# A change to a kernel

A Trainium2 kernel in raw Bass. Each change is traced through the code before it is run; then its result is given, and at the end why.

## The inputs

The reference program's inputs, by name, type and shape:

~~~text
x: float32 [64, 32, 256]
cond_2048: float32 [64, 256]
L0_cond_W_ih: float32 [256, 768]
L0_cond_W_hh: float32 [256, 768]
L0_cond_b_ih: float32 [768]
L0_cond_b_hh: float32 [768]
L0_attn_Wq: float32 [2048, 256]
L0_attn_Wk: float32 [2048, 256]
L0_attn_Wv: float32 [2048, 256]
L0_attn_Wo: float32 [256, 2048]
L0_attn_gq: float32 [128]
L0_attn_gk: float32 [128]
L0_cond2_b: float32 [256]
L0_ffn_w_gate: float32 [1024, 256]
L0_ffn_w_up: float32 [1024, 256]
L0_ffn_w_down: float32 [256, 1024]
L0_ffn_ln_weight: float32 [1024]
L1_cond_W_emb: float32 [256, 512]
L1_cond_b_emb: float32 [512]
L1_cond_g_norm: float32 [256]
L1_cond_W_qkv: float32 [256, 768]
L1_cond_g_q: float32 [16]
L1_cond_g_k: float32 [16]
L1_cond_W_out: float32 [256, 256]
L1_attn_gamma: float32 [256]
L1_attn_Wq: float32 [256, 2048]
L1_attn_Wkv: float32 [256, 256]
L1_attn_Wo: float32 [2048, 256]
L1_ffn_w_fc: float32 [1024, 256]
L1_ffn_w_proj: float32 [256, 1024]
~~~

## The kernel

This version passes the check below. Parts that the changes do not touch are left out, as marked.

~~~python
from contextlib import ExitStack
import numpy as np
import concourse.bass as bass
from concourse import mybir
F32 = mybir.dt.float32
BF16 = mybir.dt.bfloat16
I32 = mybir.dt.int32
ALU = mybir.AluOpType
ACT = mybir.ActivationFunctionType
AX = mybir.AxisListType
P = 128
B, T, D = 64, 32, 256
# ... lines 13 to 15 left out
F = 1024
KF = F // P
GB = P // T
NA = 8
# ... lines 20 to 22 left out
GA = TA // P
# ... lines 24 to 51 left out
        self.sem, self.per_trip, self.n = sem, per_trip, 0
# ... lines 53 to 61 left out
def layers(nc, io, out):
    with ExitStack() as ctx:
# ... lines 64 to 84 left out
        work = sb("work", [P, 13312])
# ... lines 86 to 93 left out
        down_q = ffn_mem[:, 2 * F:3 * F].bitcast(BF16).rearrange("p (k n) -> p k n", k=KF)
        ln_row = ffn_mem[:, 3 * F:4 * F]
        fc_t = ffn_mem[:, 0:2 * F].rearrange("p (k n) -> p k n", k=KD)
        proj_t = ffn_mem[:, 2 * F:4 * F].rearrange("p (k n) -> p k n", k=KF)
# ... lines 98 to 103 left out
        def bank(b):
            return psum[:, b, :]
# ... lines 106 to 136 left out
        late = W5_PARTS[-1][0]
# ... lines 138 to 144 left out
        def w5_piece(q):
            return gru_mem[:, (q - late) * PC:(q - late + 1) * PC] if q >= late else w5[:, q * PC:(q + 1) * PC]
# ... lines 147 to 174 left out
        def hidden_bufs(area):
            return (area[:, 0:1024], area[:, 1024:2048], area[:, 2048:2560].bitcast(BF16),
                    area[:, 2560:3072].bitcast(BF16).rearrange("p (f n) -> p f n", f=KF), area[:, 3072:4096])
# ... lines 178 to 194 left out
        c_qk = work[:, 1024:2048].rearrange("p (g n) -> p g n", g=GA)
        c_sq = work[:, 2048:3072].rearrange("p (g n) -> p g n", g=GA)
# ... lines 197 to 221 left out
        h2_t = h_all[:, 0].rearrange("p b t -> p (b t)").rearrange("p (f n) -> p f n", f=KF)
# ... lines 223 to 225 left out
        relu = states[:, 1024:1536].rearrange("p (u n) -> p u n", u=2)
# ... lines 227 to 248 left out
                                      ("cand_on", 1), ("cand_in", 2), ("carry_on", 2)))
        proj_sum, proj_kept, pick_sum, ss_kept, ss_turned, ms_on, r_on, s_sum, at_on, z_on, e_on, pt_on, p_on, p2_on, \
            pv_sum, ot_on = \
            (tally(n, k) for n, k in (
                ("proj_sum", TILES), ("proj_kept", TILES), ("pick_sum", PAIRS), ("ss_kept", 1), ("ss_turned", 1),
                ("ms_on", 1), ("r_on", 1), ("s_sum", PAIRS), ("at_on", 1),
                ("z_on", 1), ("e_on", 1), ("pt_on", 1), ("p_on", 1), ("p2_on", 1), ("pv_sum", PAIRS), ("ot_on", PAIRS)))
        rms_step = tally("rms_step", 10)
        soft_step, gain_on = tally("soft_step", 7), tally("gain_on", 0)
        wo_sum, x1_on, x1_turned, xt_on, conv_on, y_turned, ytok_on, yq_on, yq_turned, yqt_on, gu_sum, sil_on, hid_on, \
            hss_on, hidw_on, hms_on, hr_on, hq_on, hq_turned, hqt_on, down_sum, x2_on, ffn_step = \
            (tally(n, k) for n, k in (
                ("wo_sum", GA), ("x1_on", GA), ("x1_turned", 1), ("xt_on", 1), ("conv_on", 2 * T), ("y_turned", 1),
                ("ytok_on", 1), ("yq_on", 1), ("yq_turned", 1), ("yqt_on", 1), ("gu_sum", 4 * GA), ("sil_on", 2 * GA),
                ("hid_on", 2 * GA), ("hss_on", GA), ("hidw_on", GA), ("hms_on", GA), ("hr_on", GA), ("hq_on", GA),
                ("hq_turned", GA), ("hqt_on", GA), ("down_sum", GA), ("x2_on", GA), ("ffn_step", 5)))
        hid_step = tally("hid_step", 10)
        wa_in, wb_in, w_out_in, xc_in, xr_in, y_out = (sem(n) for n in ("wa_in", "wb_in", "w_out_in", "xc_in", "xr_in", "y_out"))
        pads_on, w_out_on = tally("pads_on", 0), tally("w_out_on", 0)
        xs_on, xms_on, xr_on, xn_on, xn_turned, xnt_on, cqkv_sum, cqkv_kept, csq_on, cqn_on, \
            cturned, ct_on, cs_sum, cz_on, ce_on, cpt_on, cp_on, cpv_sum, co_on, cw_sum, lv_on, lr_on, lb_on, xl_on = \
            (tally(n, k) for n, k in (
                ("xs_on", GA), ("xms_on", 1), ("xr_on", 1), ("xn_on", 1), ("xn_turned", 1), ("xnt_on", 1),
                ("cqkv_sum", 3), ("cqkv_kept", 3), ("csq_on", GA), ("cqn_on", GA), ("cturned", GA),
                ("ct_on", GA), ("cs_sum", GA), ("cz_on", GA), ("ce_on", GA), ("cpt_on", GA), ("cp_on", GA),
                ("cpv_sum", GA), ("co_on", GA), ("cw_sum", GA), ("lv_on", 1), ("lr_on", 1), ("lb_on", 1),
                ("xl_on", 1)))
        xl_turned, xlt_on, kv_sum, kr_on, v1_on, qh_sum, q_on, sc_sum, z1_on, e1_on, p1_on, pv1_sum, o1_on, \
            wo1_sum, x3_on = \
            (tally(n, k) for n, k in (
                ("xl_turned", 1), ("xlt_on", 1), ("kv_sum", 2), ("kr_on", 1), ("v1_on", 1), ("qh_sum", H), ("q_on", H),
                ("sc_sum", GA), ("z1_on", GA), ("e1_on", GA), ("p1_on", GA), ("pv1_sum", BA),
                ("o1_on", BA), ("wo1_sum", GA), ("x3_on", GA)))
        x3_turned, xt2_on, conv2_on, fc_sum, relu_on, h2_on, res_on, pj_sum, y_on = \
            (tally(n, k) for n, k in (
                ("x3_turned", 1), ("xt2_on", 1), ("conv2_on", 2 * T), ("fc_sum", KF), ("relu_on", KF), ("h2_on", KF),
                ("res_on", 1), ("pj_sum", 1), ("y_on", 1)))
        c_step, r_step = tally("c_step", 26), tally("r_step", 11)
        block = ctx.enter_context(nc.Block())
        def x1_of(c):
            return x1 if c % 2 else x1_late
        def hid_bufs(c):
            return hid_of[isinstance(c, int) and c == NA - 1]
        def o1_of(c):
            return o1_first if isinstance(c, int) and c == 0 else o1_t
        def rows_of(c):
            return first_rows if isinstance(c, int) and c == 0 else x_c
        def ffn1(c):
            if isinstance(c, int) and c == NA - 1:
                return x_c, *(work[:, j * 512:(j + 1) * 512].rearrange("p (k n) -> p k n", k=KD) for j in range(2))
            return x3_buf, x3_t, y3_homes[c % 2]
        def fc_out(c, f):
            return bank(f % 2)[:, 0:TA] if c >= NA - 2 else bank(6 + f % 2)[:, 0:TA]
        def wo_out(c, g):
            return bank(g)[:, 0:D] if isinstance(c, int) and c == NA - 1 else bank(3)[:, g * D:(g + 1) * D]
        def row_bank(c):
            return 2 if isinstance(c, int) and c == 0 else 4
        def cqk_bank(c, g):
            return 3 - g if isinstance(c, int) and c == 0 else 5
        def cv_out(c, g):
# ... lines 309 to 316 stand in the diff
            return 5 if isinstance(c, int) and c == 0 else 7
        def wo1_bank(g):
            return 3 if g else 5
        def cs_bank(g):
            return 5 - g
        HN, RZ, IN = (slice(a * P, b * P) for a, b in ((0, 1), (1, 3), (3, 4)))
        def of_half(j):
            return slice(j * B, (j + 1) * B)
        @block.sync
        def _(sp):
            for dst, src in ((bias_f, "gru_bias"), (pick_f, "bias_pick")):
                sp.dma_start(dst, io[src]).then_inc(bias_in, 16)
            for dst, src in ((w_ih, io["W_ih"]), (x_steps[:, :, 0:4 * B], io["x_steps"][:, :, 0:4 * B])):
                sp.dma_start(dst, src).then_inc(gru_in, 16)
            sp.dma_start(w5[:, 0:PC], io["w5"][:, 0:PC]).then_inc(w5_first_in, 16)
            sp.dma_start(w5[:, PC:], io["w5"][:, PC:]).then_inc(w5_in, 16)
            sp.dma_start(x_steps[:, :, 4 * B:], io["x_steps"][:, :, 4 * B:])\
                .then_inc(steps_in, 16)
            for dst, src in ((trig[:], "trig"), (cols[:, 0:12], "cols"), (ln_row, "ln_row"),
                             (kmask[:], "kmask"), (shrink_tab[:], "shrinks")):
                sp.dma_start(dst, io[src]).then_inc(const_in, 16)
            sp.dma_start(w_big[:, 2, :], io["Wv"]).then_inc(wv_in, 16)
            for j, src in enumerate(("Wq", "Wk")):
                sp.dma_start(w_big[:, j, :], io[src]).then_inc(wqk_in, 16)
            sp.dma_start(w_big[:, 3, :], io["Wo"]).then_inc(wo_in, 16)
            def store_values(pair):
                for n in range(V_TILES):
                    sp.wait_ge(v_kept.sem, V_TILES * pair + n + 1)
                    for s in range(2):
                        sp.dma_start(v_dram[:, bass.ds(2 * pair + s, 1), n * 512:(n + 1) * 512],
                                     v_stage[s * B:(s + 1) * B, n % 2, :].unsqueeze(1)).then_inc(v_out[n % 2], 16)
            def store_w5(n):
                begin, end = W5_PARTS[n]
                if n:
                    sp.wait_ge(w5_out, 16 * n)
                sp.wait_ge(w5_on.sem, end)
                sp.dma_start(w5_dram[:, begin * PC:end * PC], gru_mem[:, 0:(end - begin) * PC] if begin == late else
                             w5[:, begin * PC:end * PC]).then_inc(w5_out, 16)
            def load_values(unit, chunk, u):
                sp.dma_start(v_tok, v_by_group[:, bass.ds(chunk * GA, GA), u * HU * HD:(u + 1) * HU * HD])\
                    .then_inc(v_in, 16)
            with sp.Fori(0, 10) as pair:
                store_values(pair)
            store_w5(0)
            with sp.Fori(0, 4) as before:
                store_values(before + 10)
            store_w5(1)
            store_values(T // 2 - 2)
            sp.wait_ge(h_on.sem, T)
            sp.wait_ge(h_kept.sem, T)
            for j, src in enumerate(("w_gate", "w_up", "w_down")):
                if j == 2:
                    sp.wait_ge(shr_err.sem, GROUPS)
                sp.dma_start(raw[j], io[src]).then_inc(raw_in, 16)
            store_values(T // 2 - 1)
            for j in range(2):
                sp.wait_ge(v_out[j], 16 * T * V_TILES // 2)
            load_values(0, 0, 0)
            sp.dma_start(w_emb[:], io["W_emb"]).then_inc(emb_in, 16)
            sp.dma_start(x_in_buf, io["x_tok"][:, 0:GA, :]).then_inc(x_in, 16)
# ... lines 377 to 448 left out
        def _(pe):
# ... lines 450 to 510 left out
            def qk_tiles(i, u, tiles):
                for n in tiles:
                    index, s, pair = (2 * i + u) * TILES + n, n % 2, n // 2
                    if not (isinstance(index, int) and index < 2):
# ... lines 515 to 523 left out
            def square_sums(unit, pair):
                pe.wait_ge(proj_kept.sem, unit * TILES + 2 * pair + 2)
                if pair == 0 and not (isinstance(unit, int) and unit == 0):
# ... lines 527 to 573 left out
            def down_turn(c, g):
# ... lines 575 to 579 left out
                for f in range(KF):
                    mm = pe.transpose(bank_bf(6)[:, f * P:(f + 1) * P], hid_q[:, f * P:(f + 1) * P], ident_bf[:])
                mm.then_inc(hq_turned.sem, 1)
            def down(c, g):
# ... lines 584 to 588 left out
                for f in range(KF):
                    mm = pe.matmul(bank(7)[:, 0:D], hq_t[:, f, :], down_q[:, f, :], start=(f == 0), stop=(f == KF - 1))
# ... lines 591 to 683 left out
            def last_chunk(i):
# ... lines 685 to 737 left out
                pe.wait_ge(cqkv_kept.sem, GA)
# ... lines 739 to 745 left out
                pe.wait_ge(cqkv_kept.sem, 3)
# ... lines 747 to 755 left out
            def turn_w5(tiles):
                for n in tiles:
# ... lines 758 to 762 left out
            def cond_qk(c, g):
                if g == 0 and not (isinstance(c, int) and c < 2):
                    pe.wait_ge(x3_on.sem, GA * (c - 2) + 1)
                for k in range(KD):
                    mm = pe.matmul(bank(cqk_bank(c, g)), xn_t[:, k, g * P:(g + 1) * P], w_qkv[:, k, 0:2 * D],
# ... lines 768 to 775 left out
            def cond_turn(c, g):
# ... lines 777 to 779 left out
                for n in range(2 * KD):
                    mm = pe.transpose(bank(4)[:, n * P:(n + 1) * P], c_qk[:, g, n * P:(n + 1) * P], ident[:])
# ... lines 782 to 844 left out
            def fc(c, tiles=range(KF)):
                if 0 in tiles:
# ... lines 847 to 849 left out
                for f in tiles:
                    if f >= 2:
                        pe.wait_ge(relu_on.sem, KF * c + f - 1)
# ... lines 853 to 864 left out
            def turn_rows(c):
                pe.wait_ge(xn_on.sem, c + 1)
                if not (isinstance(c, int) and c == 0):
                    pe.wait_ge(cz_on.sem, GA * c)
                channels_first(bank(row_bank(c)), xn).then_inc(xn_turned.sem, 1)
            def pj(c, groups):
                if 0 in groups:
                    pe.wait_ge(h2_on.sem, KF * c + KF)
                for g in groups:
                    for f in range(KF):
                        mm = pe.matmul(pj_out(c, g), h2_t[:, f, g * P:(g + 1) * P], proj_t[:, f, :],
                                       start=(f == 0), stop=(f == KF - 1))
                    if isinstance(c, int) and c == NA - 1:
                        mm.then_inc(pj_sum.sem, 1)
                if GA - 1 in groups and not (isinstance(c, int) and c == NA - 1):
                    mm.then_inc(pj_sum.sem, 1)
            def chunk1(i, cond, rot, ffn, prep, late):
                ci, ni = i + 1, i - 1
                begun = isinstance(i, int) and i == 0
                e = NA - 1
                if isinstance(i, int) and i == 1:
# ... lines 886 to 903 left out
                if cond:
                    pe.wait_ge(cqkv_kept.sem, 3 * ci + 1)
# ... lines 906 to 924 left out
                elif rot:
                    for h in range(2, 10, 2):
                        q_heads(i, range(h, h + 2))
                        if late:
                            fc(ni - 1, range(h - 2, h))
                if cond:
                    pe.wait_ge(cqkv_kept.sem, 3 * ci + 3)
# ... lines 932 to 950 left out
                else:
# ... lines 952 to 964 left out
                    if late:
# ... lines 966 to 968 left out
                    if late and cond:
# ... lines 970 to 973 left out
                if cond:
                    if late:
# ... lines 976 to 1032 left out
        def _(act):
# ... lines 1034 to 1065 left out
            def squares(n):
                act.wait_ge(rest_on.sem, n + 1)
                lower, upper = w5_tmp[n % NG][:, 0:HALF, :], w5_tmp[n % NG][:, HALF:GROUP, :]
                act.activation(lower, lower, ACT.Square)
                act.activation(upper, upper, ACT.Square, bias=less_col[:]).then_inc(sq_on.sem, 1)
# ... lines 1071 to 1099 left out
            def keep_qk(unit, tiles):
                for n in tiles:
                    index, s, pair = unit * TILES + n, n % 2, n // 2
                    act.wait_ge(proj_sum.sem, index + 1)
                    if isinstance(unit, int) and unit == 0:
# ... lines 1105 to 1116 left out
                    if not (isinstance(unit, int) and unit == 0 and pair < 2):
                        act.wait_ge(pick_sum.sem, unit * PAIRS + pair - 1)
                    act.activation(sq[:, pair % 2 * 2 + s, :], bank(n % 2), ACT.Square).then_inc(proj_kept.sem, 1)
            def rest_squares(n):
                act.wait_ge(rest_set.sem, n + 1)
                rest_sq.raised_by(act.activation(rest_tmp[n % 2], rest_tmp[n % 2], ACT.Square))
# ... lines 1123 to 1128 left out
            def keep_means(unit):
                act.wait_ge(ss_turned.sem, unit + 1)
                if not (isinstance(unit, int) and unit == 0):
# ... lines 1132 to 1135 left out
            def spread_probs(unit):
                act.wait_ge(pt_on.sem, unit + 1)
                if isinstance(unit, int) and unit == 0:
# ... lines 1139 to 1148 left out
            def keep_outputs(unit, u, tiles):
                for n in tiles:
# ... lines 1151 to 1161 left out
            def hidden_squares(c, g):
# ... lines 1163 to 1166 left out
                act.activation(junk, hid, ACT.Square, accum_out=h_ss).then_inc(hss_on.sem, 1)
# ... lines 1168 to 1258 left out
                row_squares(0)
                keep_qk(v, (7,))
                act.wait_ge(wo_sum.sem, GA * i)
                keep_outputs(u, 0, range(PAIRS))
                keep_sums(v)
                keep_means(v)
                scale_rows(0)
                exps(v)
                keep_y(c)
                keep_cond_qk(0, 0, 1)
                spread_probs(v)
                keep_cond_qk(0, 1, 2)
                keep_outputs(v, 1, range(PAIRS))
                keep_yq(c)
                silu(c, 0)
                keep_cond_turned(0, 0)
                silu(c, 1)
                hidden_squares(c, 0)
                keep_cond_turned(0, 1)
                silu(c, 2)
                cond_exps(0, 0)
                act.wait_ge(pads_on.sem, 2)
                keep_cond_v(0)
                keep_x1(i)
                silu(c, 3)
                cond_exps(0, 1)
                spread_cond_probs(0, 0)
                hidden_squares(c, 1)
                keep_hidden(c, 0)
                row_squares(1)
                keep_cond_outputs(0, 0)
                spread_cond_probs(0, 1)
                keep_hidden(c, 1)
                keep_cond_outputs(0, 1)
                scale_rows(1)
                apply_norm(0)
            def keep_w5(tiles):
                for n in tiles:
                    act.wait_ge(w5_turned.sem, n + 1)
                    src = bank(n % 2).rearrange("p (j n) -> p j n", j=4)
                    if n < 4:
                        dst = fc_t[:, :, 2 * n * P:(2 * n + 2) * P].rearrange("p k (o n) -> p o k n", o=2)
                        src = src.rearrange("p (o k) n -> p o k n", o=2)
                    else:
                        o, f0 = (n - 4) // 2, 4 * (n % 2)
                        dst = proj_t[:, f0:f0 + 4, o * P:(o + 1) * P]
                    w5_kept.raised_by(act.activation(dst, src, ACT.Copy))
            def row_squares(c):
                act.wait_ge(xc_in, 16 * c + 16)
                for g in range(GA):
                    if not (isinstance(c, int) and c == 0 and g == 0):
                        act.wait_ge(xs_on.sem, GA * c + g)
                    act.activation(square_junk, rows_of(c)[:, g, :], ACT.Square, scale=float(D ** -0.5),
                                   accum_out=x_ms[:, g:g + 1]).then_inc(xs_on.sem, 1)
            def scale_rows(c):
                act.wait_ge(xr_on.sem, c + 1)
                if not (isinstance(c, int) and c == 0):
                    act.wait_ge(xn_turned.sem, c)
                for g in range(GA):
                    ins = act.activation(xn[:, g, :], rows_of(c)[:, g, :], ACT.Copy, scale=x_rms[:, g:g + 1])
# ... lines 1319 to 1324 stand in the diff
                for g in range(GA):
                    by_pair = cv_out(c, g).rearrange("p (h s d) -> p h s d", s=2, d=CD)
                    for s in range(2):
                        ins = act.activation(c_v[:, g, s::2, s * CD:(s + 1) * CD], by_pair[:, :, s, :], ACT.Copy)
                ins.then_inc(cqkv_kept.sem, 1)
            def keep_cond_turned(c, g):
                act.wait_ge(cturned.sem, GA * c + g + 1)
                act.activation(c_q_t[:, g].rearrange("p k n -> p (k n)"), bank(4)[:, 0:KD * P], ACT.Copy)
                if not (isinstance(c, int) and c == 0 and g == 0):
                    act.wait_ge(cs_sum.sem, GA * c + g)
                src = bank(4)[:, KD * P:2 * KD * P].rearrange("p (k b j) -> p k b j", k=KD, b=GB)
                for h in range(HU):
                    ins = act.activation(k_blocks[:, :, :, h, :], src, ACT.Copy, scale=kmask[:, h:h + 1])
                ins.then_inc(ct_on.sem, 1)
            def spread_cond_probs(c, g):
                act.wait_ge(cpt_on.sem, GA * c + g + 1)
                if isinstance(c, int) and c == 0 and g == 0:
                    act.wait_ge(pv_sum.sem, UNITS * PAIRS)
                else:
                    act.wait_ge(cpv_sum.sem, GA * c + g)
                for b in range(GB):
                    rows = slice(b * T, (b + 1) * T)
                    ins = act.activation(probs_t[rows, :, rows], c_p[rows, :].rearrange("p (h i) -> p h i", h=H), ACT.Copy)
                ins.then_inc(cp_on.sem, 1)
            def apply_norm(c):
                act.wait_ge(lb_on.sem, c + 1)
                for g in range(GA):
                    ins = act.activation(xl[:, g, :], bank(cw_bank(c))[:, g * D:(g + 1) * D], ACT.Identity,
                                         bias=l_b[:, g:g + 1], scale=l_r[:, g:g + 1])
                ins.then_inc(xl_on.sem, 1)
            def cond_exps(c, g):
                act.wait_ge(cz_on.sem, GA * c + g + 1)
                act.activation(c_att[:, g], c_att[:, g], ACT.Exp).then_inc(ce_on.sem, 1)
            def keep_cond_outputs(c, g):
                act.wait_ge(cpv_sum.sem, GA * c + g + 1)
                if not (isinstance(c, int) and c == 0 and g == 0):
                    act.wait_ge(cw_sum.sem, GA * c + g)
                act.activation(c_o.rearrange("p k n -> p (k n)"), bank(co_bank(c))[:, 0:KD * P], ACT.Copy).then_inc(co_on.sem, 1)
            def rot_exps(c, g):
                act.wait_ge(z1_on.sem, GA * c + g + 1)
                act.activation(r_att[:, g], r_att[:, g], ACT.Exp).then_inc(e1_on.sem, 1)
            def keep_rot_outputs(c, g):
                if g == 0 and not (isinstance(c, int) and c == 0):
                    act.wait_ge(wo1_sum.sem, GA * c)
                for n in range(g * GB, (g + 1) * GB):
                    act.wait_ge(pv1_sum.sem, BA * c + n + 1)
                    act.activation(o1_of(c)[:, :, n * T:(n + 1) * T], bank((2 + n) % 4).rearrange("p (h i) -> p h i", h=H),
                                   ACT.Copy).then_inc(o1_on.sem, 1)
            def keep_x3(c):
                act.wait_ge(x3_turned.sem, c + 1)
                if c and not (isinstance(c, int) and c == NA - 1):
                    act.wait_ge(conv2_on.sem, 2 * T * c)
                act.activation(ffn1(c)[1].rearrange("p k n -> p (k n)"), bank(7), ACT.Copy).then_inc(xt2_on.sem, 1)
            def keep_residual(c):
                act.wait_ge(y_out, 16 * c + 16)
                act.activation(y_buf.rearrange("p g n -> p (g n)"), x3_buf.rearrange("p g n -> p (g n)"),
                               ACT.Copy).then_inc(res_on.sem, 1)
            def relus(c, tiles):
                for f in tiles:
                    act.wait_ge(fc_sum.sem, KF * c + f + 1)
# ... lines 1385 to 1393 stand in the diff
                e = NA - 1
                if rot:
                    act.wait_ge(xl_turned.sem, i + 1)
                    for k in range(KD):
                        ins = act.activation(xl_t[:, k, :], bank(0)[:, k * TA:(k + 1) * TA], ACT.Copy,
                                             scale=cols[:, GM0 + k:GM0 + k + 1])
                    ins.then_inc(xlt_on.sem, 1)
                if cond:
                    keep_cond_qk(ci, 0, 1)
                if begun:
                    keep_y(e)
                if cond:
                    keep_cond_qk(ci, 1, 2)
                if rot:
                    act.wait_ge(kv_sum.sem, 2 * i + 2)
                    act.activation(v1[:].rearrange("p g n -> p (g n)"), bank(0)[:, 0:GA * HD], ACT.Copy).then_inc(v1_on.sem, 1)
                if ffn and rot:
                    keep_x3(ni)
                if cond:
                    keep_cond_v(ci)
                if late:
                    relus(ni - 1, range(KF))
                if begun:
                    keep_yq(e)
                    silu(e, 0)
                    silu(e, 1)
                    hidden_squares(e, 0)
                if cond:
                    keep_cond_turned(ci, 0)
                if begun:
                    silu(e, 2)
                    silu(e, 3)
                    hidden_squares(e, 1)
                if cond:
                    keep_cond_turned(ci, 1)
                if begun:
                    keep_hidden(e, 0)
                if rot:
                    rot_exps(i, 0)
                    rot_exps(i, 1)
                if begun:
                    keep_hidden(e, 1)
                if cond:
                    cond_exps(ci, 0)
                if rot:
                    keep_rot_outputs(i, 0)
                if cond:
                    spread_cond_probs(ci, 0)
                if rot:
                    keep_rot_outputs(i, 1)
                if cond:
                    cond_exps(ci, 1)
                    keep_cond_outputs(ci, 0)
                    if prep and not begun:
                        row_squares(i + 2)
                    spread_cond_probs(ci, 1)
                    keep_cond_outputs(ci, 1)
                if ffn and cond:
                    keep_residual(ni)
                if rot and not cond:
                    keep_x3(i)
                if ffn and ni >= NA - 2:
                    relus(ni, range(KF))
# ... lines 1457 to 1476 left out
            keep_values(T // 2 - 1, 1)
            sum_raw(2)
            for i in range(NA - 1):
                chunk(i)
            last_chunk(NA - 1)
            chunk1(0, True, True, False, True, False)
            chunk1(1, True, True, True, True, False)
            for i in range(2, NA - 2):
                chunk1(i, True, True, True, True, True)
            chunk1(NA - 2, True, True, True, False, True)
            chunk1(NA - 1, False, True, True, False, True)
            chunk1(NA, False, False, True, False, False)
        @block.gpsimd
        def _(pool):
            const_on.raised_by(pool.memset(ones[:], 1.0))
            const_on.raised_by(pool.memset(minus_half[:], -0.5))
            const_on.raised_by(pool.memset(magic_col[:], MAGIC))
            const_on.raised_by(pool.memset(top_col[:], MAGIC + QMAX))
            const_on.raised_by(pool.memset(less_col[:], -float(QMAX)))
            const_on.raised_by(pool.memset(rms_eps[:], 1e-6))
            const_on.raised_by(pool.memset(head_eps[:], 1e-5))
            const_on.raised_by(pool.memset(picks[:], 0.0))
            pool.wait_ge(const_on.sem, 8)
            const_on.raised_by(pool.memset(picks[:, PAIRS - 1:PAIRS], 1.0 / HD))
            def times_base(q):
                pool.wait_ge(in_step.sem, in_step.at(q + 1, 0))
                pool.tensor_tensor(blocks(w5_piece(q)), blocks(w5[:, q * PC:(q + 1) * PC]), per_block(inv_base), ALU.mult)\
                    .then_inc(w5_based.sem, 1)
            def times_scale(q):
                piece = w5_piece(q)
                pool.wait_ge(out_step.sem, out_step.at(q + 1, 0))
                pool.tensor_tensor(blocks(piece), blocks(piece), per_block(scale5), ALU.mult).then_inc(w5_on.sem, 1)
            for q in range(3):
                times_base(q)
            for q in range(3, PIECES):
                times_scale(q - 3)
                if q >= late:
                    pool.wait_ge(hid_sum.sem, (q - late + 1) * PC // B + 1)
                times_base(q)
            times_scale(PIECES - 3)
            pool.wait_ge(w5_out, 16)
            pool.wait_ge(in_step.sem, in_step.at(PIECES + 1, 0))
            rest_based.raised_by(pool.tensor_tensor(blocks(rest), blocks(w5[:, REST_AT:]), per_block(rest_inv), ALU.mult))
            times_scale(PIECES - 2)
            def head_rms(unit):
                pool.wait_ge(ms_on.sem, unit + 1)
                if not (isinstance(unit, int) and unit == 0):
                    pool.wait_ge(z_on.sem, unit)
                pool.tensor_tensor(qk_r, qk_ms, minus_half[:, 0:2 * GA * HU], ALU.pow).then_inc(r_on.sem, 1)
            def hidden_rms(c, g):
                pool.wait_ge(hms_on.sem, GA * c + g + 1)
                pool.tensor_tensor(h_r, h_ms, minus_half[:, 0:1], ALU.pow).then_inc(hr_on.sem, 1)
            def chunk(i, tail, ffn):
                head_rms(2 * i)
                if tail:
                    hidden_rms(i - 2, 0)
                    hidden_rms(i - 2, 1)
            def row_rms(c):
                pool.wait_ge(xs_on.sem, GA * c + GA)
# ... lines 1536 to 1562 stand in the diff
                    norm_rms(i + 1)
            pool.wait_ge(rest_on.sem, GROUPS)
            pool.wait_ge(h_on.sem, T)
            pool.memset(probs_t[:], 0.0).then_inc(pads_on.sem, 1)
            times_scale(PIECES - 1)
            chunk(0, False, False)
            chunk(1, False, True)
            pool.wait_ge(rest_set.sem, NG + 1)
            rest_done.raised_by(pool.tensor_tensor(blocks(rest), blocks(rest), per_block(rest_scale), ALU.mult))
            with pool.Fori(0, NA - 3) as last:
                chunk(last + 2, True, True)
            head_rms(UNITS - 2)
# ... lines 1575 to 1581 stand in the diff
            hidden_rms(NA - 2, 1)
            row_rms(1)
            norm_rms(0)
            chunk1(0, True, True, False, True, False)
            chunk1(1, True, True, True, True, False)
            for i in range(2, NA - 2):
                chunk1(i, True, True, True, True, True)
            chunk1(NA - 2, True, True, True, False, True)
            chunk1(NA - 1, False, True, True, False, True)
            chunk1(NA, False, False, True, False, False)
        @block.vector
        def _(dve):
            def link(ins, step=prep_step, trip=0, fill=None):
                step.raised_by(ins)
                if fill is not None:
                    next(fill, None)
                dve.wait_ge(step.sem, step.at(trip, step.n))
            def conv(c, lags, x, y, in_on, halves, conv_on, bias):
                for lag in lags:
                    for k in range(KD):
                        tap = taps[:, k, B - 1 - lag:B - lag]
                        src = x[:, k, :].rearrange("p (b t) -> p b t", t=T)
                        dst = y[:, k, :].rearrange("p (b t) -> p b t", t=T)
                        if lag == 0:
                            if k < halves:
                                dve.wait_ge(in_on.sem, c * halves + k + 1)
                            ins = dve.tensor_scalar(dst, src, tap, bias[:, k:k + 1] if bias is not None else None,
                                                    ALU.mult, ALU.add if bias is not None else ALU.bypass)
                        else:
                            dve.wait_ge(conv_on.sem, 2 * T * c + KD * lag + k - 1)
                            ins = dve.scalar_tensor_tensor(dst[:, :, lag:], src[:, :, :T - lag], tap,
                                                           dst[:, :, lag:], ALU.mult, ALU.add)
                        ins.then_inc(conv_on.sem, 1)
            def rsqrt(link_up, y, x, tmp):
                link_up(dve.tensor_scalar(tmp.bitcast(I32), x.bitcast(I32), 1, None, ALU.logical_shift_right))
                link_up(dve.tensor_scalar(y.bitcast(I32), tmp.bitcast(I32), -1.0, float(0x5f3759df), ALU.mult, ALU.add))
                for _ in range(3):
                    link_up(dve.tensor_tensor(tmp, y, y, ALU.mult))
                    link_up(dve.scalar_tensor_tensor(tmp, tmp, -0.5, x, ALU.mult, ALU.mult))
                    link_up(dve.scalar_tensor_tensor(y, tmp, 1.5, y, ALU.add, ALU.mult))
            def per_row(ap, n):
                return ap.unsqueeze(2).broadcast_to([ap.shape[0], ap.shape[1], n])
            dve.wait_ge(bias_in, 16 * 2)
            bias_on.raised_by(dve.tensor_copy(bias_pick, pick_f[:, 0:P]))
            for j in range(2):
                link(dve.tensor_copy(bias_rows, bias_f))
                link(dve.scalar_tensor_tensor(bias_f, bias_rows, pick_f[:, P + 1 + j:P + 2 + j], bias_f, ALU.mult, ALU.add))
            bias_on.raised_by(dve.tensor_copy(bias_rows, bias_f))
            dve.wait_ge(rows_in, 16 * 2)
            def piece_in(q):
                def slink(ins):
                    link(ins, in_step, q)
                if q:
                    dve.wait_ge(w5_based.sem, q)
                slink(dve.tensor_reduce(amax, blocks(w5[:, q * PC:(q + 1) * PC]), AX.X, ALU.max, apply_absolute_value=True))
                in_step.raised_by(dve.tensor_scalar(bases[:, q * PB:(q + 1) * PB], amax, 1e-8, 1.0 / QMAX, ALU.max, ALU.mult))
                slink(dve.tensor_scalar(base, amax, 1e-8, 1.0 / QMAX, ALU.max, ALU.mult))
                slink(dve.reciprocal(inv_base, base))
                in_step.end_trip()
            def piece_out(q, part):
# ... lines 1642 to 1815 left out
            def soft_out(unit):
# ... lines 1817 to 1823 left out
                if not (isinstance(unit, int) and unit == 0):
# ... lines 1825 to 1827 left out
                if isinstance(unit, int) and unit == 0:
# ... lines 1829 to 1880 left out
            def add_ffn(c, g):
                dve.wait_ge(down_sum.sem, GA * c + g + 1)
                if g == 0 and not (isinstance(c, int) and c == 0):
# ... lines 1884 to 1970 left out
                conv1(range(16, T))
                soft_in(v)
                film_rows(0, clink)
                soft_out(v)
                quantise_y(c, flink)
                ffn_step.end_trip()
                cond_rms(0, clink)
                cond_norm(0, 0, clink)
                cond_norm(0, 1, clink)
                dve.wait_ge(w_out_in, 16)
                for k in range(KD):
                    diagonal = w_out[:, k, k * P:(k + 1) * P]
                    ins = dve.tensor_tensor(diagonal, diagonal, ident[:], ALU.add)
                w_out_on.raised_by(ins)
                hidden(c, 0, (0, 1))
                cond_soft_in(0, 0, clink)
                weigh(c, 0)
                dve.wait_ge(x_in, 16 * NA)
                dve.wait_ge(x2_on.sem, GA * c)
                for g in range(GA):
                    add_attention(i, g)
                hidden(c, 1, (0,))
                quantise_hidden(c, 0, hlink)
                cond_soft_out(0, 0, clink)
                cond_soft_in(0, 1, clink)
                hidden(c, 1, (1,))
                weigh(c, 1)
                cond_soft_out(0, 1, clink)
                quantise_hidden(c, 1, hlink)
                hid_step.end_trip()
                conv_last(range(0, 6))
                add_ffn(c, 0)
                conv_last(range(6, 12))
                layer_norm(0, clink)
                c_step.end_trip()
                add_ffn(c, 1)
                film_rows(1, lambda ins: link(ins, c_step, 1))
                conv_last(range(12, T))
            def conv_last(lags):
                conv(NA - 1, lags, x_t, y_t, xt_on, 1, conv_on, cols[:, B0:B0 + KD])
            def by_sequence(ap):
                return ap.rearrange("p (b t) -> p b t", t=T)
            def of_step(tab, n):
                return tab.unsqueeze(1).broadcast_to([P, n, T])
            def film_rows(c, clink):
                def of_sequence(j, k):
                    return film[:, j, k, bass.ds(c * BA, BA)].unsqueeze(2).broadcast_to([P, BA, T])
                dve.wait_ge(xn_turned.sem, c + 1)
                for j, op in ((0, ALU.mult), (1, ALU.add)):
                    for k in range(KD):
                        src = bank(row_bank(c))[:, k * TA:(k + 1) * TA] if j == 0 else xn_t[:, k, :]
                        ins = dve.tensor_tensor(by_sequence(xn_t[:, k, :]), by_sequence(src), of_sequence(j, k), op)
                    if j == 0:
                        clink(ins)
                ins.then_inc(xnt_on.sem, 1)
            def cond_rms(c, clink):
                for g in range(GA):
                    dve.wait_ge(csq_on.sem, GA * c + g + 1)
                    clink(dve.tensor_reduce(c_ms[:, 32 * g:32 * g + 32],
                                            c_sq[:, g, :].rearrange("p (e d) -> p e d", d=CD), AX.X, ALU.add))
                clink(dve.tensor_scalar(c_ms, c_ms, 1.0 / CD, 1e-6, ALU.mult, ALU.add))
                rsqrt(clink, c_r, c_ms, c_tmp)
            def cond_norm(c, g, clink):
                part = c_qk[:, g, :].rearrange("p (e d) -> p e d", d=CD)
                dve.tensor_tensor(part, part, per_row(c_r[:, 32 * g:32 * g + 32], CD), ALU.mult).then_inc(cqn_on.sem, 1)
            def cond_soft_in(c, g, clink):
                dve.wait_ge(cs_sum.sem, GA * c + g + 1)
                scores = bank(cs_bank(g)).rearrange("p (h j) -> p h j", h=H)
                clink(dve.tensor_reduce(c_max, scores, AX.X, ALU.max))
                dve.tensor_tensor(c_att[:, g], scores, per_row(c_max, T), ALU.subtract).then_inc(cz_on.sem, 1)
            def cond_soft_out(c, g, clink):
                dve.wait_ge(ce_on.sem, GA * c + g + 1)
                clink(dve.tensor_reduce(c_sum, c_att[:, g], AX.X, ALU.add))
                clink(dve.reciprocal(c_sum, c_sum))
                clink(dve.tensor_tensor(c_att[:, g], c_att[:, g], per_row(c_sum, T), ALU.mult))
                if not (isinstance(c, int) and c == 0 and g == 0):
                    dve.wait_ge(cp_on.sem, GA * c + g)
                dve.transpose(c_p, c_att[:, g].rearrange("p e j -> p (e j)")).then_inc(cpt_on.sem, 1)
            def layer_norm(c, clink):
                dve.wait_ge(cw_sum.sem, GA * c + GA)
                for g in range(GA):
                    ins = dve.bn_stats(l_bn[:, g, :], bank(cw_bank(c))[:, g * D:(g + 1) * D])
                clink(ins)
                dve.tensor_tensor(l_mean, l_bn[:, :, 1], l_bn[:, :, 4], ALU.add)
                dve.tensor_tensor(l_var, l_bn[:, :, 2], l_bn[:, :, 5], ALU.add)
                clink(dve.tensor_tensor(l_d, l_bn[:, :, 1], l_bn[:, :, 4], ALU.subtract))
                dve.tensor_scalar(l_mean, l_mean, -0.5, None, ALU.mult)
                dve.tensor_scalar(l_var, l_var, 1.0 / D, 1e-5, ALU.mult, ALU.add)
                clink(dve.scalar_tensor_tensor(l_d, l_d, 0.25, l_d, ALU.mult, ALU.mult))
                dve.tensor_tensor(l_ms, l_var, l_d, ALU.add).then_inc(lv_on.sem, 1)
            def turn_k(c, rlink):
                dve.wait_ge(kv_sum.sem, 2 * c + 1)
                for j, tabs in enumerate(((cos_k, sin_k2), (sin_k, cos_k2))):
                    for s in range(2):
                        ins = dve.tensor_tensor(by_sequence((k_rot, k_tmp)[j][:, s, :]),
                                                by_sequence(bank(1)[:, j * TA:(j + 1) * TA]),
                                                of_step(tabs[s], BA), ALU.mult)
                rlink(ins)
                dve.tensor_tensor(k_rot.rearrange("p s n -> p (s n)"), k_rot.rearrange("p s n -> p (s n)"),
                                  k_tmp.rearrange("p s n -> p (s n)"), ALU.add).then_inc(kr_on.sem, 1)
            def turn_q(c, heads):
                for h in heads:
                    dve.wait_ge(qh_sum.sem, H * c + h + 1)
                    src = by_sequence(bank((h + 2) % 4)[:, 0:TA])
                    dve.tensor_tensor(by_sequence(q_cos[:, h, :]), src, of_step(cos_q, BA), ALU.mult)
                    yield
                    dve.tensor_tensor(by_sequence(q_sin[:, h, :]), src, of_step(sin_q, BA), ALU.mult).then_inc(q_on.sem, 1)
                    yield
            def rot_soft_in(c, g, rlink):
                att1 = r_att[:, g]
                dve.wait_ge(sc_sum.sem, GA * c + g + 1)
                if not (isinstance(c, int) and c == 0):
                    dve.wait_ge(p1_on.sem, GA * c - GA + g + 1)
                rlink(dve.transpose(att1.rearrange("p e j -> p (e j)"), bank(2 + g)))
                rlink(dve.tensor_reduce(r_max, att1, AX.X, ALU.max))
                dve.tensor_tensor(att1, att1, per_row(r_max, T), ALU.subtract).then_inc(z1_on.sem, 1)
            def rot_soft_out(c, g, rlink):
                att1 = r_att[:, g]
                dve.wait_ge(e1_on.sem, GA * c + g + 1)
                rlink(dve.tensor_reduce(r_sum, att1, AX.X, ALU.add))
                rlink(dve.reciprocal(r_sum, r_sum))
                rlink(dve.tensor_tensor(att1, att1, per_row(r_sum, T), ALU.mult))
                dve.transpose(p1_t[:, g, :], att1.rearrange("p e j -> p (e j)")).then_inc(p1_on.sem, 1)
            def add_attention1(c, groups=range(GA)):
                if 0 in groups:
# ... lines 2096 to 2100 left out
            def chunk1(i, cond, rot, ffn, prep, late):
# ... lines 2102 to 2106 left out
                def conv2(lags):
                    if ffn and rot:
                        if 0 in lags and ni == 1:
                            dve.wait_ge(y_out, 16)
                        if 0 in lags and ni >= 2:
                            dve.wait_ge(fc_sum.sem, KF * (ni - 1))
                        conv(ni, lags, *ffn1(ni)[1:], xt2_on, 1, conv2_on, None)
                heads = turn_q(i, range(H)) if rot else iter(())
                begun = isinstance(i, int) and i == 0
# ... lines 2116 to 2172 left out
                if late:
# ... lines 2174 to 2244 left out
    x, cond = a["x"], a["cond_2048"]
# ... lines 2246 to 2303 left out
~~~

## The check

Each version is built for the chip and then run in the instruction-level simulator with its race detector on. The run must end, and the outputs must be finite and agree with the reference within bounds. A version can fail by a data race, a semaphore race, a deadlock, NaN or inf, wrong values, a read of memory that it has not written, or a refusal by the build. The simulator fills memory that was never written with NaN and refuses most reads of bytes that still belong to an earlier tile. The race detector takes semaphore waits and drains, with what follows from them, as order. Queue order serves between TensorE's matmuls and transposes, except in the row-tile case below; on another engine it does not order a compute instruction's write after an earlier compute instruction's read, whatever the distance. It also counts as data races, when nothing orders them, two engines on one PSUM bank and 32-partition quadrant, reads included; two matmuls from different row tiles of one tiling mode into one bank and quadrant; and two Pool instructions in which different Q7 cores both read or both write the same 16 partitions, the cores being counted from each operand's start partition. A wait on an engine's compute instruction covers its earlier compute instructions. Most reads of SBUF or PSUM bytes last written under another tensor's name are refused, padding included.

## Change 1, to the kernel above

~~~diff
--- before.py
+++ after.py
@@ -309,8 +309,6 @@
             return bank(2 if isinstance(c, int) and c == 0 else 4)[:, g * D:(g + 1) * D]
         def pj_out(c, g):
             return bank(6 + g)[:, 0:D] if isinstance(c, int) and c == NA - 1 else bank(6)[:, g * D:(g + 1) * D]
-        def own_squares(c):
-            return isinstance(c, int) and c >= NA - 2
         def co_bank(c):
             return 2 if isinstance(c, int) and c == 0 else 6
         def cw_bank(c):
@@ -1319,6 +1317,7 @@
                 ins.then_inc(xn_on.sem, 1)
             def keep_cond_qk(c, g, n):
                 act.wait_ge(cqkv_sum.sem, 3 * c + n)
+                act.activation(c_sq[:, g, :], bank(cqk_bank(c, g)), ACT.Square).then_inc(csq_on.sem, 1)
                 act.activation(c_qk[:, g, :], bank(cqk_bank(c, g)), ACT.Copy).then_inc(cqkv_kept.sem, 1)
             def keep_cond_v(c):
                 act.wait_ge(cqkv_sum.sem, 3 * c + 3)
@@ -1385,9 +1384,8 @@
                     if f >= 2:
                         act.wait_ge(h2_on.sem, KF * c + f - 1)
                     act.activation(relu[:, f % 2, :], fc_out(c, f), ACT.Relu).then_inc(relu_on.sem, 1)
-                    if own_squares(c):
-                        act.wait_ge(relu_on.sem, KF * c + f + 1)
-                        act.activation(h2_t[:, f, :], relu[:, f % 2, :], ACT.Square).then_inc(h2_on.sem, 1)
+                    act.wait_ge(relu_on.sem, KF * c + f + 1)
+                    act.activation(h2_t[:, f, :], relu[:, f % 2, :], ACT.Square).then_inc(h2_on.sem, 1)
             def chunk1(i, cond, rot, ffn, prep, late):
                 ci, ni = i + 1, i - 1
                 begun = isinstance(i, int) and i == 0
@@ -1536,27 +1534,15 @@
                 pool.tensor_tensor(x_ms, x_ms, rms_eps[:], ALU.add).then_inc(xms_on.sem, 1)
                 pool.wait_ge(xms_on.sem, c + 1)
                 pool.tensor_tensor(x_rms, x_ms, minus_half[:, 0:GA], ALU.pow).then_inc(xr_on.sem, 1)
-            def cond_squares(c):
-                for g in range(GA):
-                    pool.wait_ge(cqkv_kept.sem, 3 * c + g + 1)
-                    pool.tensor_tensor(c_sq[:, g, :], c_qk[:, g, :], c_qk[:, g, :], ALU.mult).then_inc(csq_on.sem, 1)
             def norm_rms(c):
                 pool.wait_ge(lv_on.sem, c + 1)
                 pool.tensor_tensor(l_r, l_ms, minus_half[:, 0:GA], ALU.pow).then_inc(lr_on.sem, 1)
                 pool.wait_ge(lr_on.sem, c + 1)
                 pool.tensor_tensor(l_b, l_mean, l_r, ALU.mult).then_inc(lb_on.sem, 1)
-            def relu_squares(c, tiles):
-                for f in (() if own_squares(c) else tiles):
-                    pool.wait_ge(relu_on.sem, KF * c + f + 1)
-                    pool.tensor_tensor(h2_t[:, f, :], relu[:, f % 2, :], relu[:, f % 2, :], ALU.mult).then_inc(h2_on.sem, 1)
             def chunk1(i, cond, rot, ffn, prep, late):
-                if cond:
-                    cond_squares(i + 1)
                 if isinstance(i, int) and i == 0:
                     hidden_rms(NA - 1, 0)
                     hidden_rms(NA - 1, 1)
-                if late:
-                    relu_squares(i - 2, range(KF))
                 if prep:
                     row_rms(i + 2)
                 if cond:
@@ -1575,7 +1561,6 @@
             hidden_rms(NA - 3, 0)
             hidden_rms(NA - 3, 1)
             row_rms(0)
-            cond_squares(0)
             pool.wait_ge(pv_sum.sem, UNITS * PAIRS)
             pads_on.raised_by(pool.memset(c_v, 0.0))
             hidden_rms(NA - 2, 0)
~~~

### Trace

**Step 1. The hunks.**
- Hunk 1 removes `own_squares`, which was true for chunks 6 and 7.
- Hunk 2 puts a Square of `bank(cqk_bank(c, g))` into `c_sq[:, g, :]` on ScalarE, raising `csq_on`, ahead of the Copy into `c_qk[:, g, :]` that raises `cqkv_kept`.
- Hunk 3 has ScalarE square `relu[:, f % 2, :]` into `h2_t[:, f, :]` for every chunk, with `relu_on` and `h2_on`.
- Hunk 4 drops Pool's `cond_squares` and `relu_squares`, with their waits on `cqkv_kept` and `relu_on`.
- Hunk 5 drops `cond_squares(0)` ahead of the `c_v` memset.

**Step 2. Names and legality.** Every use of `own_squares`, `cond_squares` and `relu_squares` in the printed code goes with its definition. The new Square reads 512 fp32 columns, one bank, and writes fp32 SBUF. ScalarE may read PSUM, and `c_sq` sits in `work` at 2048:3072, two rows of 512. The shapes match.

**Step 3. Counts of `csq_on`.** One increment per (c, g): values 1, 2 for c=0; 3, 4 for c=1; 15, 16 for c=7. `cond_rms` waits for `GA * c + g + 1`, the same numbers. Only ScalarE raises it now, in the order g=0, g=1. No count is off.

**Step 4. PSUM reuse.** For c=0 the banks are 3 and 2; for c≥1 both groups use bank 5. In chunk1, PE waits `cqkv_kept` at `3 * ci + 1` and later at `3 * ci + 3`. The Square is issued before the Copy that raises `cqkv_kept`, and a wait on an engine's compute instruction covers its earlier compute instructions. PE therefore cannot overwrite under the Square on account of these waits.

**Step 5. Overwriting `c_sq` for the next chunk.** Can ScalarE write `c_sq` for c=1 while VectorE still reduces c=0? ScalarE passed `act.wait_ge(cturned.sem, GA * c + g + 1)` in `keep_cond_turned(0, 1)`. The transposes behind `cturned` read the normalised `c_qk`, whose VectorE producer follows the linked reductions. PE's own wait is in left-out lines 777 to 779, but the data it needs comes from `cqn_on`. The old value has been read.

**Step 6. First use of `c_sq`, c=0.** Pool used to write it after `row_rms(0)`. ScalarE's `scale_rows(0)` waits `xr_on` at 1, raised at the end of `row_rms(0)`, before `keep_cond_qk(0, 0, 1)`. All Pool work ahead of that point, with what it waited for, is thus covered. Which earlier tensors share `work` 2048:3072, and whether ScalarE itself touched them, stands in left-out lines.

**Step 7. Who reads `c_qk` after the move?** VectorE runs, in `last_chunk`:

`cond_rms(0, clink)`, `cond_norm(0, 0, clink)`, `cond_norm(0, 1, clink)`.

`cond_rms` waits only `dve.wait_ge(csq_on.sem, GA * c + g + 1)`. `cond_norm` has no wait at all; it reads and writes `part = c_qk[:, g, :]` in place. What made the copy visible before? Pool's `pool.wait_ge(cqkv_kept.sem, 3 * c + g + 1)` stood before each square, so `csq_on` at 2 implied `cqkv_kept` at 2, hence both copies complete. That wait left with hunk 4.

The new ScalarE order for c=0 is:
- Square g=0, `csq_on` = 1
- Copy g=0, `cqkv_kept` = 1
- Square g=1, `csq_on` = 2
- Copy g=1, `cqkv_kept` = 2

VectorE waits `csq_on` ≥ 2. That covers Square g=1 and everything earlier, Copy g=0 included, so `cond_norm(0, 0)` is ordered. It does not cover Copy g=1, which is issued after Square g=1. `cond_norm(0, 1)` reads and rewrites `c_qk[:, 1, :]` with nothing ordering it after that Copy.

**Step 8. Is there another path from Copy g=1 to VectorE?** The links inside `cond_rms` and `rsqrt` wait on `c_step`, raised by VectorE's own instructions. `cond_norm(0, 0)` adds no wait. Earlier on VectorE come `film_rows(0)`, which waits `xn_turned`, then `soft_out(v)` and `quantise_y(c, flink)`. Their bodies are partly left out. The exponentials that `soft_out(v)` consumes and the `keep_y(c)` result that `quantise_y` consumes are both issued on ScalarE before `keep_cond_qk(0, 0, 1)`. `keep_yq(c)`, issued after Copy g=1, consumes what `quantise_y` produces, so `quantise_y` cannot depend on it. No data dependence of these gives the missing edge. The wait on `w_out_in` and the `w_out` additions come after `cond_norm(0, 1)`. The suspicion stands.

In time, the second reduction and the long `rsqrt` chain probably let the Copy finish, so values may be right. A race detector goes by order and not by distance, and both a read after write and a write after write are unordered here.

**Step 9. Middle and last trips.** For c=4, `csq_on` ≥ 10 covers Square g=1 but not Copy g=1; c=7 has 16 likewise. VectorE's chunk1 body is mostly left out, so another wait could cover those chunks. Chunk 0 does not need them.

**Step 10. The relu squares.** For c=3, f=0: relu gives `relu_on` 25, the wait for 25 passes, and the square gives `h2_on` 25. At f=2 the wait is `h2_on` ≥ 25, already raised by this engine; f=7 waits 30. For f=0 of the next chunk, reuse of relu slot 0 rests on `fc_sum`: `pj(c-1)` waits for `h2_on` at its full count, and if it precedes `fc(c)` on PE that closes both the slot and `h2_t`. The PE order inside chunk1 is partly left out, and Pool's version hung on the same `fc_sum`. ScalarE waits only for its own increments in addition, so no new cycle appears.

**Step 11. Pool's lost waits.** Before `memset(c_v)` Pool lost `cqkv_kept` ≥ 2 but keeps `pv_sum` at its final value, which depends on `spread_probs(v)`, the ScalarE work between the two copies. For `l_r` and `l_b`, `norm_rms(i+1)` waits `lv_on`, which follows `cw_sum`, which needs `keep_cond_outputs(i+1)`, issued after `apply_norm(i)`. For `x_rms`, `row_rms` waits `xs_on`, raised by row squares issued after the previous `scale_rows`. These hold.

**Step 12. Weighing.** Counts, operands, banks and the relu path give no failure in the printed lines. The first fault is in chunk 0: ScalarE's Copy into `c_qk[:, 1, :]` against VectorE's `cond_norm(0, 1)`, since `csq_on` is now raised before the Copy and no other wait covers it. It is unordered on every schedule. The forecast is a data race report on `work` columns 1536:2048.

Verdict before the run: it fails with a data race (chance of passing: 4 in 100).

### Result

The version failed with a data race.

~~~text
RaceCondition: Single-core race (core 0)
READ(work) without proper synchronization with prior op WRITE(work) which is Activation instruction #878, but this READ is only synchronized with Activation instructions through #877.
Prior Instruction I-8604 : ACT Activation out=[dt.float32@work_set+1536:[[13312, 128], [1, 512]]] in=[dt.float32@psum_set+1024:[[4096, 128], [1, 512]], 0, 1, 0] func=ActivationFunctionType.Copy  update:S[cqkv_kept]++1
Current Instruction I-12909 : DVE TensorTensor out=[dt.float32@work_set+1536:[[13312, 128], [1, 512]]] in=[dt.float32@work_set+1536:[[13312, 128], [1, 512]], dt.float32@stats_set+104:[[448, 128], [1, 32], [0, 16]]] op=AluOpType.mult  update:S[cqn_on]++1
~~~

## Trying a fix

Step 7 found it: I-8604 is Copy g=1 (Activation #878), I-12909 `cond_norm(0, 1)`, and `csq_on` covers only through #877, the Square. VectorE needs `cqkv_kept`; swapping the two activations instead would let PE overwrite the bank under the Square.

~~~diff
--- before.py
+++ after.py
@@ -2017,4 +2017,5 @@
                 rsqrt(clink, c_r, c_ms, c_tmp)
             def cond_norm(c, g, clink):
+                dve.wait_ge(cqkv_kept.sem, 3 * c + g + 1)
                 part = c_qk[:, g, :].rearrange("p (e d) -> p e d", d=CD)
                 dve.tensor_tensor(part, part, per_row(c_r[:, 32 * g:32 * g + 32], CD), ALU.mult).then_inc(cqn_on.sem, 1)
~~~

`cqkv_kept` rises three times a chunk, so `3 * c + g + 1` counts exactly the Copy of group g, in every chunk that calls `cond_norm`. That Copy follows its Square with no wait between, so no new cycle appears. All increments shown come from ScalarE in order. The remaining risk is a second race hidden behind this one, in the relu squares or an order that Pool's dropped waits carried through left-out lines; the trace makes that unlikely. Chance of passing: 86 in 100.

The patched version passed the check.

The pass confirms that the added wait supplies the missing edge, and no second fault showed behind it. It cures the fault and gives up no part of the change. For g=0 the wait repeats order that `csq_on` at `GA * c + 2` already brings through `cond_rms`. All callers share the definition, so the patch reaches every call; the calls for the later chunks stand in left-out lines. The patched version was not run on a chip.

## Why change 1 failed

The check's rule that a wait on an engine's compute instruction covers its earlier compute instructions decides the case: it does not reach the next instruction on that queue. In the passing kernel Pool's `cond_squares` waited for `cqkv_kept` at `3 * c + g + 1` before it raised `csq_on`, so the order passed through Pool to VectorE.

The chip is exposed too: the Trainium skill's architecture overview calls unsynchronised access by independent engines to one memory a real hazard. The reductions and the `rsqrt` chain likely give the Copy time to land, but nothing guarantees it (not run).

The trace in hindsight. The trace's verdict was right, and step 7 decided it; step 12 named the columns that the message shows.

Step 8 rested partly on left-out bodies of `soft_out` and `quantise_y`; the reported race settles that they give no edge. Step 9 left later chunks open: the failing run stopped before showing them, and the patched version passed with the wait in all of them, which does not tell whether they needed it. Steps 10 and 11 lean on a PE order and on calls inside `chunk1` that are partly left out; the pass of the patched version bears out their conclusions under the check. Step 10 is wrong that the reuse of relu slot 0 rests on `fc_sum`: ScalarE's own wait for `relu_on` at f=7 already covers the Square of f=6, which stands before that Relu on the queue. Only the reuse of `h2_t` needs order from PE.

To carry over. When work moves from one engine to another and its wait goes with it, list every read and write that relied on that wait through the moved work's semaphore. Then check that the new increment comes after each access that these must follow, or that another wait orders them.
